# A change to a kernel

A Trainium2 kernel in raw Bass. Each change is traced through the code before it is run; then its result is given, and at the end why.

## The kernel

This version passes the check below. Parts that the changes do not touch are left out, as marked.

~~~python
from contextlib import ExitStack, contextmanager
import concourse.bass as bass
from concourse import mybir
P = 128
LN_EPS = 1e-5
F32 = mybir.dt.float32
U8 = mybir.dt.uint8
F32R = mybir.dt.float32r
BF16 = mybir.dt.bfloat16
ALU = mybir.AluOpType
ACT = mybir.ActivationFunctionType
AX = mybir.AxisListType
@contextmanager
def cleared_semaphores(nc, prefix):
    taken = []
    def sem(name):
        taken.append(nc.alloc_semaphore(f"{prefix}_{name}"))
        return taken[-1]
# ... lines 19 to 40 stand in the diff
    import numpy as np
    r, c = np.arange(P)[:, None], np.arange(P)[None, :]
    joins = [((r // (2 * n) == c // (2 * n)) & ((c // n) % 2 == 1) & ((r // n) % 2 == 0)).astype(np.float32)
             for n in (1, 2, 4, 8, 16, 32, 64)]
    return {"ident": np.eye(P, dtype=np.float32), "upto": (r <= c).astype(np.float32),
            "after": (r > c).astype(np.float32),
            "joins": np.ascontiguousarray(np.stack(joins, 1))}
def decay_mixer(nc, psum, consts, x_in, x_out, w):
    BATCH, N, D = x_in.shape
    KD = D // P
# ... lines 51 to 103 stand in the diff
        s_conv = sem("s_conv")
        s_tap = sem("s_tap")
        s_xc = sem("s_xc")
        s_pdt, s_pv, s_pg, s_pp = sem("s_pdt"), sem("s_pv"), sem("s_pg"), sem("s_pp")
        s_arg = sem("s_arg")
        s_ex = sem("s_ex")
        s_dt = sem("s_dt")
# ... lines 111 to 117 stand in the diff
        s_cd = sem("s_cd")
        s_cexp = sem("s_cexp")
        s_car = sem("s_car")
        s_fin = sem("s_fin")
        s_sig = sem("s_sig")
        s_pm = sem("s_pm")
        s_gm = sem("s_gm")
# ... lines 125 to 382 stand in the diff
    HID = w_gate.shape[1]
    KD = D // P
    TT = 512
    SUB = TT // P
    TILES = ROWS // TT
    R = 4
    BLK = HID // (P * R)
    HALVES = 2
    HB = BLK // HALVES
    STEPS = HALVES * TILES
    W = P * R
    with ExitStack() as ctx:
        def sb(n, shape, dt=F32):
            return ctx.enter_context(nc.sbuf_tensor(f"{name}_{n}", shape, dt))
        sem = ctx.enter_context(cleared_semaphores(nc, name))
        part = nc.dram_tensor(f"{name}_part", (ROWS, D), F32, kind="Internal").ap()
        ident = sb("ident", [P, P])
        mhalf = sb("mhalf", [P, SUB])
# ... lines 401 to 408 left out
        stats = sb("stats", [P, SUB, 6])
        mean2, mean, gap, gap2, var, var_eps = (
            sb(n, [P, SUB]) for n in ("mean2", "mean", "gap", "gap2", "var", "var_eps"))
        rstd = sb("rstd", [P, SUB])
        silu = sb("silu", [P, 2, TT])
# ... lines 414 to 424 left out
        s_x = sem("s_x")
        s_res = sem("s_res")
        s_var = sem("s_var")
        s_half = sem("s_half")
        s_rstd = sem("s_rstd")
        s_ln = sem("s_ln")
        s_xn = sem("s_xn")
        s_tr = sem("s_tr")
        s_xhi = sem("s_xhi")
        s_xlo = sem("s_xlo")
        s_gate = sem("s_gate")
# ... lines 436 to 447 left out
        GATE, UP, DOWN = range(3)
# ... lines 449 to 460 left out
        block = ctx.enter_context(nc.Block())
        @block.sync
        def _(sp):
            def load_piece(q):
                j, kind = pieces[q]
                if q >= 2:
                    sp.wait_ge(s_hi, q - 1)
                    sp.wait_ge(s_lo, q - 1)
                if kind == DOWN:
                    src = w_down.rearrange("(b g r) n -> b g (r n)", g=P, r=R)[j]
                    dst = stage[:, q % 2, :]
                else:
                    src = (w_gate, w_up)[kind].rearrange("(k p) n -> p k n", p=P)[:, :, j * W:(j + 1) * W]
                    dst = stage[:, q % 2, :].rearrange("p (k n) -> p k n", n=W)
                sp.dma_start(dst, src).then_inc(s_piece[q % 2], 16)
            def load_next(t):
                sp.wait_ge(s_xn, SUB * (t + 1))
                sp.dma_start(x_tok[:, :, :], tiles(x_in)[(t + 1) % TILES]).then_inc(s_x, 16)
            def load_sum(t):
                sp.dma_start(x_res[:, :, :], tiles(x_in if t < TILES else part)[t % TILES]).then_inc(s_res, 16)
            def store_sum(t):
                sp.wait_ge(s_sum, SUB * (t + 1))
                sp.dma_start(tiles(part if t < TILES else x_out)[t % TILES], x_res[:, :, :]).then_inc(s_store, 16)
                sp.wait_ge(s_store, 16 * (t + 1))
            def tiles(ap):
                return ap.rearrange("(t s p) d -> t p s d", p=P, s=SUB)
            sp.dma_start(ident[:, :], consts["ident"]).then_inc(s_const, 16)
            sp.dma_start(x_tok[:, :, :], tiles(x_in)[0]).then_inc(s_x, 16)
# ... lines 489 to 504 left out
        def _(pool):
            pool.memset(mhalf[:, :], -0.5).then_inc(s_half, 1)
            pool.wait_ge(s_half, 1)
            def rstd_of(t):
                pool.wait_ge(s_var, t + 1)
                pool.tensor_tensor(rstd[:, :], var[:, :], mhalf[:, :], ALU.pow).then_inc(s_rstd, 1)
            def low_part(q):
                raw, hi, lo = piece(q)
                pool.wait_ge(s_hi, q + 1)
                pool.tensor_tensor(lo, raw, hi, ALU.subtract).then_inc(s_lo, 1)
# ... lines 515 to 526 left out
        def _(act):
            def high_part(q):
                raw, hi, _ = piece(q)
# ... lines 530 to 534 left out
            def to_xT(t):
                for k in range(KD):
                    act.wait_ge(s_tr, KD * t + k + 1)
                    bank = (gate_ps if k < 2 else up_ps)[:, k % 2, :]
# ... lines 539 to 582 left out
        def _(dve):
            LN = SUB + 6
# ... lines 585 to 661 left out
            def transposes(t):
                for i in range(SUB):
                    pe.wait_ge(s_xn, SUB * t + i + 1)
                for k in range(KD):
                    bank = (gate_ps if k < 2 else up_ps)[:, k % 2, :]
                    for i in range(SUB):
                        mm = pe.transpose(bank[:, i * P:(i + 1) * P], xn[:, i, k * P:(k + 1) * P], ident[:, :])
                    mm.then_inc(s_tr, 1)
# ... lines 670 to 730 left out
def delta_mixer(nc, psum, consts, x_in, x_out, w):
    ROWS, D = x_in.shape
    BATCH = 2
    KD = D // P
    SUBS = ROWS // P
    CHUNKS = SUBS // BATCH
    KH = 8
    VH = 16
    PAIRS = CHUNKS // 2
    U = 4
    TAPS = 4
# ... lines 742 to 747 left out
    GROUPS = 4
# ... lines 749 to 751 left out
    with ExitStack() as ctx:
        def sb(n, shape, dt=F32):
            return ctx.enter_context(nc.sbuf_tensor(f"b_{n}", shape, dt))
        sem = ctx.enter_context(cleared_semaphores(nc, "b"))
        ident = sb("ident", [P, P])
        upto = sb("upto", [P, P])
        after = sb("after", [P, P])
# ... lines 759 to 761 left out
        full = sb("full", [P, P])
        joins = sb("joins", [P, len(LEVELS), P])
        new_part = sb("new_part", [P, LV, U * P // 2], U8)
        mhalf = sb("mhalf", [P, U])
# ... lines 766 to 777 left out
        stats = sb("stats", [P, SUBS, 6])
        mean2, mean, gap, gap2, var, var_eps, rstd, mhalf16 = (
            sb(n, [P, SUBS]) for n in ("mean2", "mean", "gap", "gap2", "var", "var_eps", "rstd", "mhalf16"))
        raw = sb("raw", [P, 4, BATCH, HALO + P])
        bank = [t[:, lo:lo + U * P].rearrange("p (u t) -> p u t", t=P) for t in psum for lo in (0, U * P)]
# ... lines 783 to 824 left out
        s_x = [sem(f"x{g}") for g in range(GROUPS)]
        block = ctx.enter_context(nc.Block())
# ... lines 827 to 832 left out
            for tile, src in ((ident, "ident"), (upto, "upto"), (after, "after"),
                              (joins, "joins"), (rows, "rows"), (norm_w, "norm_w"), (w_ba, "w_ba"),
                              (taps_all, "taps")):
# ... lines 836 to 862 left out
            pool.tensor_tensor(rstd[:, :], var[:, :], mhalf16[:, :], ALU.pow).then_inc(s["rstd"], 1)
# ... lines 864 to 866 left out
                pool.sem_inc(s["gate"], 1)
# ... lines 868 to 903 left out
                pool.sem_inc(s["gate"], 1)
# ... lines 905 to 1035 left out
            def project(f, m, n):
                copy_qk_or_v(0, n)
                copy_qk_or_v(1, n)
                first_taps(f, m, n)
                copy_z(f, m, n)
# ... lines 1041 to 1122 left out
            dve.tensor_tensor(var[:, :], var_eps[:, :], gap2[:, :], ALU.add).then_inc(s["var"], 1)
# ... lines 1124 to 1166 left out
            def convolve(f, n, tap):
                for i in range(4):
                    if tap == 1:
                        dve.wait_ge(s["tap"], 4 * n + i + 1)
                    else:
                        dve.wait_ge(s["conv"], 12 * n + 4 * (tap - 2) + i + 1)
                    dve.scalar_tensor_tensor(f.conv[:, i, :, :], raw[:, i, :, tap:tap + P],
                                             taps[:, i, tap:tap + 1], f.conv[:, i, :, :],
                                             ALU.mult, ALU.add).then_inc(s["conv"], 1)
# ... lines 1176 to 1242 left out
                    dve.tensor_copy(f.Tt[0:HP, :, HP:P], f.right[0:HP, :, HP:P]).then_inc(f.s["T"], 1)
# ... lines 1244 to 1268 left out
            def gated(f, m):
                dve.wait_ge(f.s["pod"], m + 1)
                dve.wait_ge(f.s["qss"], U * (m + 1))
                dve.tensor_tensor(f.o[:, :, :], f.right[:, :, :], f.qs[:, :, :], ALU.add).then_inc(f.s["o"], 1)
                dve.wait_ge(f.s["o"], m + 1)
                dve.wait_ge(f.s["zact"], m + 1)
                dve.wait_ge(f.s["pd"], m + 1)
                dve.tensor_tensor(f.xf[:, :, :], f.o[:, :, :], f.z_act[:, :, :], ALU.mult).then_inc(f.s["xf"], 1)
# ... lines 1277 to 1281 left out
            def normalised(f, m):
                dve.wait_ge(f.s["rn"], m + 1)
                dve.tensor_tensor(u4(f.rnq[:, :]), u4(f.rn[:, :]), b4(f.rqs[:, 0:2]), ALU.mult).then_inc(f.s["rnq"], 1)
                dve.wait_ge(f.s["rnq"], m + 1)
                dve.wait_ge(f.s["pd"], m + 1)
                dve.tensor_tensor(f.xn[:, :, :], f.xf[:, :, :],
                                  f.rnq[:, :].rearrange("p (u t) -> p u t", t=1).to_broadcast([P, U, P]), ALU.mult
                                  ).then_inc(f.s["xn"], 1)
            def add_up(f, m, c):
                for b in range(BATCH):
                    dve.wait_ge(f.s["po"], 2 * m + b + 1)
                    dst = acc[:, bass.ds(c + b * CHUNKS, 1), :].rearrange("p c d -> p (c d)")
                    dve.tensor_tensor(dst, dst, flat(f.left if b == 0 else f.right), ALU.add
                                      ).then_inc(f.s["acc"], 1)
# ... lines 1296 to 1373 left out
        def _(pe):
# ... lines 1375 to 1425 left out
            def tokens(f, m):
# ... lines 1427 to 1509 left out
            def project_out(f, m):
                pe.wait_ge(f.s["xnT"], m + 1)
# ... lines 1512 to 1626 left out
def layer_stack(nc, ins, out):
# ... lines 1628 to 1630 left out
    with ExitStack() as ctx:
        psum = [ctx.enter_context(nc.psum_tensor(f"banks_{i}", (P, 1024), F32)) for i in range(4)]
        decay_mixer(nc, psum, ins, ins["x"], x1, ins)
        ffn = (ins["ffn_gate"], ins["ffn_up"], ins["ffn_down"])
        feed_forward(nc, psum, "f1", ins, x1, x2, *ffn)
        delta_mixer(nc, psum, ins, x2, x3, ins)
        feed_forward(nc, psum, "f2", ins, x3, out.rearrange("b n d -> (b n) d"), *ffn)
def _laid_out(i):
    import numpy as np
    heads_a, key_heads = 16, 8
# ... lines 1641 to 1647 stand in the diff
    per_head = [taps[:keys].reshape(key_heads, 1, P, -1), taps[keys:2 * keys].reshape(key_heads, 1, P, -1),
                taps[2 * keys:].reshape(key_heads, 2, P, -1)]
    rows = np.stack([i["L0_attn_b_dt_bias"], i["L0_attn_b_A_log"]])
# ... lines 1651 to 1660 stand in the diff
        "w_ba": ba.transpose(1, 0, 2, 3).reshape(-1, width).T.reshape(tiles, P, -1).transpose(1, 0, 2),
        "b_qkvz": i["L0_attn_b_w_qkvz"].T,
        "b_out": i["L0_attn_b_w_out"].T,
        "taps": np.concatenate(per_head, 1).transpose(2, 0, 1, 3),
    }
def kernel(**inputs):
    import numpy as np
    import concourse.bacc as bacc
    from concourse.bass_utils import run_bass_kernel_spmd
# ... lines 1670 to 1674 left out
    shape = inputs["L0_attn_a_x"].shape
# ... lines 1676 to 1679 left out
~~~

## The check

Each version is built for the chip and then run in the instruction-level simulator with its race detector on. The run must end, and the outputs must be finite and agree with the reference within bounds. A version can fail by a data race, a semaphore race, a deadlock, NaN or inf, wrong values, a read of memory that it has not written, or a refusal by the build. The simulator fills memory that was never written with NaN and refuses most reads of bytes that still belong to an earlier tile.

## Change 1, to the kernel above

~~~diff
--- before.py
+++ after.py
@@ -19,22 +19,28 @@
     yield sem
     nc.clear_and_free_semaphores(taken)
     nc.all_engine_barrier()
+def layer_a_order():
+    import numpy as np
+    heads, head, tiles = 16, 32, 4
+    part = head // (2 * tiles)
+    j, h, half, i = np.meshgrid(np.arange(tiles), np.arange(heads), np.arange(2), np.arange(part), indexing="ij")
+    return (h * head + half * (head // 2) + j * part + i).reshape(-1)
 def layer_a_tables():
     import numpy as np
-    tokens, head = 1024, 32
+    tokens, head, tiles, group = 1024, 32, 4, 8
     inv = (1.0 / 10000.0 ** (np.arange(0, head, 2, dtype=np.float32) / np.float32(head))).astype(np.float32)
     angle = np.arange(tokens, dtype=np.float32)[None, :] * inv[:, None]
-    row = np.arange(P) % (head // 2)
+    row = np.arange(tiles)[None, :] * (group // 2) + (np.arange(P) % (group // 2))[:, None]
     rot = np.zeros((P, P), np.float32)
     for m in range(P):
-        h, e = divmod(m, head)
-        if e < head // 2:
-            rot[h * head + e + head // 2, m] = -1.0
+        h, e = divmod(m, group)
+        if e < group // 2:
+            rot[h * group + e + group // 2, m] = -1.0
         else:
-            rot[h * head + e - head // 2, m] = 1.0
+            rot[h * group + e - group // 2, m] = 1.0
     within = np.ones((P, tokens), np.float32)
     within[:, ::64] = 0.0
-    eye = (np.arange(P)[:, None] % head == np.arange(head)[None, :]).astype(np.float32)
+    eye = (np.arange(P)[:, None] % group == np.arange(group)[None, :]).astype(np.float32)
     return {"ident": np.eye(P, dtype=np.float32), "rot": rot, "cos": np.cos(angle)[row], "sin": np.sin(angle)[row],
             "within": within, "eye_head": eye}
 def layer_b_tables():
@@ -51,53 +57,62 @@
     SUB = N // P
     HALF = N // 2
     TAPS = 4
+    CONV = TAPS - 1
     CH = 64
     NCH = N // CH
+    RMS_EPS = 1e-6
+    LN = SUB + 6
+    EARLY = 6
     with ExitStack() as ctx:
         def sb(n, shape, dt=F32):
             return ctx.enter_context(nc.sbuf_tensor(f"a_{n}", shape, dt))
         sem = ctx.enter_context(cleared_semaphores(nc, "a"))
         ident = sb("ident", [P, P])
         rot = sb("rot", [P, P])
-        cos, sin = sb("cos", [P, N]), sb("sin", [P, N])
+        cos, sin = sb("cos", [P, KD, N]), sb("sin", [P, KD, N])
         within = sb("within", [P, N])
         ones = sb("ones", [P, NCH])
-        mhalf = sb("mhalf", [P, SUB])
+        mhalf = sb("mhalf", [P, 2, SUB])
         w_in = sb("w_in", [P, KD, 3 * D])
         w_out = sb("w_out", [P, KD, D])
-        mix = sb("mix", [P, KD, D])
-        mix_rows = sb("mix_rows", [P, KD, D // 32])
-        eye_head = sb("eye_head", [P, 32])
+        mix = sb("mix", [P, P])
+        mix_rows = sb("mix_rows", [P, 16])
+        eye_head = sb("eye_head", [P, P // 16])
         cols = sb("cols", [P, 3 + TAPS, KD])
         x = sb("x", [P, SUB, D])
         y = sb("y", [P, SUB, D])
         stats = sb("stats", [P, SUB, 6])
-        mean2, mean, gap, gap2, var, var_eps, rstd, msq, msq_eps, rrms = (
-            sb(n, [P, SUB]) for n in ("mean2", "mean", "gap", "gap2", "var", "var_eps", "rstd", "msq", "msq_eps",
-                                      "rrms"))
-        xnT = sb("xnT", [P, KD, TAPS - 1 + N])
+        mean2, gap, gap2, var_sum, var_mean, var = (
+            sb(n, [P, SUB]) for n in ("mean2", "gap", "gap2", "var_sum", "var_mean", "var"))
+        mean, grown, shift = (sb(n, [P, BATCH, SUB]) for n in ("mean", "grown", "shift"))
+        floor = sb("floor", [P, 2, SUB])
+        rs = sb("rs", [P, BATCH, 2, SUB])
+        xnT = sb("xnT", [P, KD, CONV + N])
         xc = sb("xc", [P, KD, N])
         gate = sb("gate", [P, KD, N])
-        final = sb("final", [P, KD, N])
-        arg, ex, dt, dec, decs, grow, fade, fade0, v, va, vb = (
-            sb(n, [P, N]) for n in ("arg", "ex", "dt", "dec", "decs", "grow", "fade", "fade0", "v", "va", "vb"))
+        final = sb("final", [P, 2, N])
+        arg, ex, dt, dec, decs, grow, fade, v, va, vb = (
+            sb(n, [P, N]) for n in ("arg", "ex", "dt", "dec", "decs", "grow", "fade", "v", "va", "vb"))
         cd, cdc, ncd, up, down, seeds, csum, carry = (
             sb(n, [P, NCH]) for n in ("cd", "cdc", "ncd", "up", "down", "seeds", "csum", "carry"))
         ps_dt, ps_v, ps_g, ps_p = banks = psum
+        halves = [slice(0, HALF), slice(HALF, N)]
+        s_first = sem("s_first")
         s_tab = sem("s_tab")
-        s_w = sem("s_w")
+        s_w = [sem(f"s_w{k}") for k in range(KD)]
+        s_cs = [sem(f"s_cs{j}") for j in range(KD)]
+        s_wo = sem("s_wo")
         s_set = sem("s_set")
         s_mix = sem("s_mix")
-        s_x = sem("s_x")
+        s_x = [sem(f"s_x{i}") for i in range(2)]
+        s_xr = sem("s_xr")
         s_ln = sem("s_ln")
         s_var = sem("s_var")
-        s_rstd = sem("s_rstd")
-        s_y = sem("s_y")
-        s_sq = sem("s_sq")
-        s_msq = sem("s_msq")
-        s_rrms = sem("s_rrms")
-        s_xy = sem("s_xy")
+        s_rs = sem("s_rs")
+        s_side = sem("s_side")
+        s_varm = sem("s_varm")
         s_yn = sem("s_yn")
+        s_xs = sem("s_xs")
         s_tr = sem("s_tr")
         s_sc = sem("s_sc")
         s_clip = sem("s_clip")
@@ -111,7 +126,6 @@
         s_dec = sem("s_dec")
         s_exps = sem("s_exps")
         s_v = sem("s_v")
-        s_gate = sem("s_gate")
         s_va = sem("s_va")
         s_vb = sem("s_vb")
         s_cum = sem("s_cum")
@@ -125,258 +139,355 @@
         s_po = sem("s_po")
         s_res = sem("s_res")
         s_store = sem("s_store")
-        LN = SUB + 6
-        CONV = TAPS - 1
+        def out_bank(i):
+            tile = (ps_dt, ps_g, ps_p, ps_v)[i // 2]
+            return tile[:, (i % 2) * HALF:(i % 2 + 1) * HALF]
         block = ctx.enter_context(nc.Block())
         @block.sync
         def _(sp):
             xr = x_in.rearrange("b (s p) d -> b p s d", p=P)
             outr = x_out.rearrange("(b s p) d -> b p s d", p=P, b=BATCH)
-            for s in range(2):
-                part = slice(s * SUB // 2, (s + 1) * SUB // 2)
-                sp.dma_start(x[:, part, :], xr[0, :, part, :]).then_inc(s_x, 16)
-            for tile, src in ((ident, "ident"), (cols, "cols"), (within, "within"), (rot, "rot"),
-                              (cos, "cos"), (sin, "sin"), (mix_rows, "mix_rows"), (eye_head, "eye_head")):
-                full = tile[:, :] if len(tile.shape) == 2 else tile[:, :, :]
-                sp.dma_start(full, w[src] if src in w else consts[src]).then_inc(s_tab, 16)
-            sp.dma_start(w_in[:, :, :], w["a_in"].rearrange("(k p) n -> p k n", p=P)).then_inc(s_w, 16)
-            sp.dma_start(w_out[:, :, :], w["a_out"].rearrange("(k p) n -> p k n", p=P)).then_inc(s_w, 16)
+            parts = [slice(0, SUB // 2), slice(SUB // 2, SUB)]
+            def load_y(b):
+                for part, done in zip(parts, s_x):
+                    sp.dma_start(y[:, part, :], xr[b, :, part, :]).then_inc(done, 16)
+            load_y(0)
+            for tile, src in ((ident, "ident"), (cols, "cols")):
+                sp.dma_start(tile[:], w[src] if src in w else consts[src]).then_inc(s_first, 16)
+            for k in range(KD):
+                sp.dma_start(w_in[:, k, :], w["a_in"][k * P:(k + 1) * P, :]).then_inc(s_w[k], 16)
+            for tile, src in ((rot, "rot"), (within, "within"), (mix_rows, "mix_rows"), (eye_head, "eye_head")):
+                sp.dma_start(tile[:], w[src] if src in w else consts[src]).then_inc(s_tab, 16)
+            for j in range(KD):
+                sp.dma_start(cos[:, j, :], consts["cos"][:, j, :]).then_inc(s_cs[j], 16)
+                sp.dma_start(sin[:, j, :], consts["sin"][:, j, :]).then_inc(s_cs[j], 16)
+                if j == 0:
+                    sp.wait_ge(s_tr, KD)
+                    load_y(1)
+                    sp.dma_start(x[:, :, :], xr[0]).then_inc(s_xr, 16)
+            sp.dma_start(w_out[:, :, :], w["a_out"].rearrange("(k p) n -> p k n", p=P)).then_inc(s_wo, 16)
             for b in range(BATCH):
-                for s in range(2):
-                    part = slice(s * SUB // 2, (s + 1) * SUB // 2)
-                    sp.wait_ge(s_res, SUB * b + (s + 1) * SUB // 2)
+                for part in parts:
+                    sp.wait_ge(s_res, SUB * b + part.stop)
                     sp.dma_start(outr[b][:, part, :], x[:, part, :]).then_inc(s_store, 16)
                 if b < BATCH - 1:
                     sp.wait_ge(s_store, 32 * (b + 1))
-                    for s in range(2):
-                        part = slice(s * SUB // 2, (s + 1) * SUB // 2)
-                        sp.dma_start(x[:, part, :], xr[b + 1, :, part, :]).then_inc(s_x, 16)
+                    sp.dma_start(x[:, :, :], xr[b + 1]).then_inc(s_xr, 16)
             sp.wait_ge(s_store, 32 * BATCH)
         @block.gpsimd
         def _(pool):
-            pool.memset(mhalf[:, :], -0.5).then_inc(s_set, 1)
+            pool.memset(mhalf[:, :, :], -0.5).then_inc(s_set, 1)
             pool.memset(ones[:, :], 1.0).then_inc(s_set, 1)
             pool.memset(carry[:, 0:1], 0.0).then_inc(s_set, 1)
-            pool.memset(xnT[:, :, 0:TAPS - 1], 0.0).then_inc(s_set, 1)
+            pool.memset(xnT[:, :, 0:CONV], 0.0).then_inc(s_set, 1)
             pool.wait_ge(s_set, 4)
-            pool.wait_ge(s_tab, 16 * 8)
-            with pool.Fori(0, BATCH) as b:
-                pool.wait_ge(s_var, b + 1)
-                pool.tensor_tensor(rstd[:, :], var[:, :], mhalf[:, :], ALU.pow).then_inc(s_rstd, 1)
-                pool.wait_ge(s_msq, b + 1)
-                pool.tensor_tensor(rrms[:, :], msq_eps[:, :], mhalf[:, :], ALU.pow).then_inc(s_rrms, 1)
+            def rsqrt_of_variance(b):
+                pool.wait_ge(s_var, 2 * (b + 1))
+                pool.tensor_tensor(rs[:, b, :, :], floor[:, :, :], mhalf[:, :, :], ALU.pow).then_inc(s_rs, 1)
+            rsqrt_of_variance(0)
+            for n in range(BATCH * KD):
+                if n == 0:
+                    rsqrt_of_variance(1)
+                j = n % KD
+                if n < KD:
+                    pool.wait_ge(s_cs[j], 32)
+                pool.wait_ge(s_v, n + 1)
+                pool.wait_ge(s_cum, 3 * n)
+                pool.tensor_tensor(va[:, :], v[:, :], cos[:, j, :], ALU.mult).then_inc(s_va, 1)
+                pool.wait_ge(s_dt, n + 1)
+                pool.wait_ge(s_vb, 2 * n + 2)
+                pool.tensor_tensor(va[:, :], vb[:, :], dt[:, :], ALU.mult).then_inc(s_va, 1)
+        @block.scalar
+        def _(act):
+            def scaled(b, k):
+                act.wait_ge(s_tr, KD * b + k + 1)
+                if b > 0:
+                    act.wait_ge(s_conv, CONV * (KD * (b - 1) + k + 1))
+                act.activation(xnT[:, k, CONV:], (ps_p if b > 0 else banks[k])[:, :], ACT.Copy,
+                               scale=cols[:, 0, k:k + 1]).then_inc(s_sc, 1)
+            def first_tap(b, k):
+                n = b * KD + k
+                act.wait_ge(s_clip, n + 1)
+                act.wait_ge(s_pg, KD * b)
+                act.activation(xc[:, k, :], xnT[:, k, 0:N], ACT.Copy, scale=cols[:, 3, k:k + 1]).then_inc(s_tap, 1)
+            def silu(b, k):
+                n = b * KD + k
+                act.wait_ge(s_conv, CONV * (n + 1))
+                act.activation(xc[:, k, :], xc[:, k, :], ACT.Silu, bias=cols[:, 1, k:k + 1]).then_inc(s_xc, 1)
+            act.wait_ge(s_first, 32)
+            act.wait_ge(s_set, 4)
+            for k in range(KD):
+                scaled(0, k)
+            for k in range(KD):
+                first_tap(0, k)
+            for b in range(BATCH):
+                for k in range(KD):
+                    silu(b, k)
                 for j in range(KD):
                     n = b * KD + j
-                    pool.wait_ge(s_v, n + 1)
-                    pool.wait_ge(s_cum, 3 * n)
-                    pool.tensor_tensor(va[:, :], v[:, :], cos[:, :], ALU.mult).then_inc(s_va, 1)
-                    pool.wait_ge(s_dt, n + 1)
-                    pool.wait_ge(s_vb, 2 * n + 2)
-                    pool.tensor_tensor(va[:, :], vb[:, :], dt[:, :], ALU.mult).then_inc(s_va, 1)
-        @block.scalar
-        def _(act):
-            act.wait_ge(s_tab, 16 * 8)
-            with act.Fori(0, BATCH) as b:
-                for i in range(SUB):
-                    act.wait_ge(s_y, SUB * b + i + 1)
-                    act.wait_ge(s_sq, SUB * b + i)
-                    act.activation(final[:, 0, 0:D], y[:, i, :], ACT.Square,
-                                   accum_out=msq[:, i:i + 1]).then_inc(s_sq, 1)
-                for k in range(KD):
-                    act.wait_ge(s_tr, KD * b + k + 1)
-                    act.activation(xnT[:, k, TAPS - 1:], banks[k][:, :], ACT.Copy,
-                                   scale=cols[:, 0, k:k + 1]).then_inc(s_sc, 1)
-                for k in range(KD):
-                    n = b * KD + k
-                    act.wait_ge(s_clip, n + 1)
-                    act.activation(xc[:, k, :], xnT[:, k, 0:N], ACT.Copy, scale=cols[:, 3, k:k + 1]).then_inc(s_tap, 1)
-                for k in range(KD):
-                    n = b * KD + k
-                    act.wait_ge(s_conv, CONV * (n + 1))
-                    act.activation(xc[:, k, :], xc[:, k, :], ACT.Silu, bias=cols[:, 1, k:k + 1]).then_inc(s_xc, 1)
-                for j in range(KD):
-                    n = b * KD + j
+                    early = {1: (0, 1), 2: (2, 3)}.get(j, ()) if b < BATCH - 1 else ()
                     act.wait_ge(s_arg, n + 1)
                     act.activation(ex[:, :], arg[:, :], ACT.Exp).then_inc(s_ex, 1)
                     act.wait_ge(s_ex, 2 * n + 1)
                     act.activation(ex[:, :], ex[:, :], ACT.Ln, bias=1.0).then_inc(s_ex, 1)
+                    if early:
+                        scaled(b + 1, early[0])
                     act.wait_ge(s_pv, n + 1)
                     act.wait_ge(s_va, 2 * n)
                     act.wait_ge(s_pp, n)
                     act.copy(v[:, :], ps_v[:, :]).then_inc(s_v, 1)
-                    act.wait_ge(s_dec, 3 * n + 3)
-                    act.activation(grow[:, :], decs[:, :], ACT.Exp, scale=-1.0).then_inc(s_exps, 1)
-                    act.activation(fade0[:, :], decs[:, :], ACT.Exp).then_inc(s_exps, 1)
+                    if early:
+                        scaled(b + 1, early[1])
+                    act.wait_ge(s_dec, 2 * n + 2)
+                    act.wait_ge(s_fin, 2 * n)
+                    act.activation(grow[:, :], dec[:, :], ACT.Exp, scale=-1.0).then_inc(s_exps, 1)
                     act.activation(fade[:, :], dec[:, :], ACT.Exp).then_inc(s_exps, 1)
                     act.wait_ge(s_cd, 3 * n + 3)
                     act.activation(up[:, :], ncd[:, :], ACT.Exp, scale=-1.0).then_inc(s_cexp, 1)
                     act.activation(down[:, :], ncd[:, :], ACT.Exp).then_inc(s_cexp, 1)
                     act.wait_ge(s_pg, n + 1)
                     act.wait_ge(s_po, SUB * b)
-                    act.copy(gate[:, j, :], ps_g[:, :]).then_inc(s_gate, 1)
-                act.wait_ge(s_gate, KD * (b + 1))
-                for j in range(KD):
-                    act.activation(gate[:, j, :], gate[:, j, :], ACT.Sigmoid).then_inc(s_sig, 1)
+                    act.activation(gate[:, j, :], ps_g[:, :], ACT.Sigmoid).then_inc(s_sig, 1)
+                if b < BATCH - 1:
+                    for k in range(KD):
+                        first_tap(b + 1, k)
         @block.vector
         def _(dve):
-            dve.wait_ge(s_tab, 16 * 8)
-            dve.wait_ge(s_set, 4)
-            for k in range(KD):
-                dve.tensor_tensor(mix[:, k, :].rearrange("p (m e) -> p m e", e=32),
-                                  mix_rows[:, k, :].rearrange("p (m e) -> p m e", e=1).to_broadcast([P, D // 32, 32]),
-                                  eye_head[:, :].rearrange("p (m e) -> p m e", m=1).to_broadcast([P, D // 32, 32]),
-                                  ALU.mult).then_inc(s_mix, 1)
-            with dve.Fori(0, BATCH) as b:
-                dve.wait_ge(s_x, 32 * (b + 1))
+            def statistics(b):
+                c = LN * b
                 for i in range(SUB):
-                    dve.bn_stats(stats[:, i, :], x[:, i, :]).then_inc(s_ln, 1)
-                c = LN * b + SUB
-                dve.wait_ge(s_ln, c)
+                    if i % (SUB // 2) == 0:
+                        dve.wait_ge(s_x[i // (SUB // 2)], 16 * (b + 1))
+                    dve.bn_stats(stats[:, i, :], y[:, i, :]).then_inc(s_ln, 1)
+                dve.wait_ge(s_ln, c + SUB)
                 dve.tensor_tensor(mean2[:, :], stats[:, :, 1], stats[:, :, 4], ALU.add).then_inc(s_ln, 1)
                 dve.tensor_tensor(gap[:, :], stats[:, :, 1], stats[:, :, 4], ALU.subtract).then_inc(s_ln, 1)
-                dve.tensor_tensor(var[:, :], stats[:, :, 2], stats[:, :, 5], ALU.add).then_inc(s_ln, 1)
-                dve.wait_ge(s_ln, c + 3)
-                dve.tensor_scalar(mean[:, :], mean2[:, :], 0.5, None, ALU.mult).then_inc(s_ln, 1)
+                dve.tensor_tensor(var_sum[:, :], stats[:, :, 2], stats[:, :, 5], ALU.add).then_inc(s_ln, 1)
+                dve.wait_ge(s_ln, c + SUB + 3)
+                dve.tensor_scalar(mean[:, b, :], mean2[:, :], 0.5, None, ALU.mult).then_inc(s_ln, 1)
                 dve.scalar_tensor_tensor(gap2[:, :], gap[:, :], 0.25, gap[:, :], ALU.mult, ALU.mult).then_inc(s_ln, 1)
-                dve.tensor_scalar(var_eps[:, :], var[:, :], 1.0 / D, LN_EPS, ALU.mult, ALU.add).then_inc(s_ln, 1)
-                dve.wait_ge(s_ln, c + 6)
-                dve.tensor_tensor(var[:, :], var_eps[:, :], gap2[:, :], ALU.add).then_inc(s_var, 1)
-                dve.wait_ge(s_tr, KD * b)
-                dve.wait_ge(s_rstd, b + 1)
+                dve.tensor_scalar(var_mean[:, :], var_sum[:, :], 1.0 / D, None, ALU.mult).then_inc(s_ln, 1)
+                dve.wait_ge(s_ln, c + SUB + 6)
+                dve.tensor_tensor(var[:, :], var_mean[:, :], gap2[:, :], ALU.add).then_inc(s_varm, 1)
+                dve.wait_ge(s_varm, b + 1)
+                dve.tensor_scalar(floor[:, 0, :], var[:, :], LN_EPS, None, ALU.add).then_inc(s_var, 1)
+                dve.tensor_scalar(floor[:, 1, :], var[:, :], 1.0 + RMS_EPS, RMS_EPS * LN_EPS, ALU.mult, ALU.add
+                                  ).then_inc(s_var, 1)
+            def normalised(b):
+                dve.wait_ge(s_rs, b + 1)
                 for i in range(SUB):
-                    dve.tensor_scalar(y[:, i, :], x[:, i, :], mean[:, i:i + 1], rstd[:, i:i + 1],
-                                      ALU.subtract, ALU.mult).then_inc(s_y, 1)
-                dve.wait_ge(s_y, SUB * (b + 1))
+                    dve.tensor_scalar(y[:, i, :], y[:, i, :], mean[:, b, i:i + 1], rs[:, b, 1, i:i + 1],
+                                      ALU.subtract, ALU.mult).then_inc(s_yn, 1)
+            def residual_terms(b):
+                dve.tensor_scalar(grown[:, b, :], rs[:, b, 0, :], 1.0, None, ALU.add).then_inc(s_side, 1)
+                dve.scalar_tensor_tensor(shift[:, b, :], mean[:, b, :], -1.0, rs[:, b, 0, :], ALU.mult, ALU.mult
+                                         ).then_inc(s_side, 1)
+            def residual(b):
+                dve.wait_ge(s_side, 2 * (b + 1))
+                dve.wait_ge(s_xr, 16 * (b + 1))
                 for i in range(SUB):
-                    dve.tensor_tensor(x[:, i, :], x[:, i, :], y[:, i, :], ALU.add).then_inc(s_xy, 1)
-                dve.wait_ge(s_sq, SUB * (b + 1))
-                dve.tensor_scalar(msq_eps[:, :], msq[:, :], 1.0 / D, 1e-6, ALU.mult, ALU.add).then_inc(s_msq, 1)
-                dve.wait_ge(s_xy, SUB * (b + 1))
-                dve.wait_ge(s_rrms, b + 1)
-                for i in range(SUB):
-                    dve.tensor_scalar(y[:, i, :], y[:, i, :], rrms[:, i:i + 1], None, ALU.mult).then_inc(s_yn, 1)
-                def clip(k):
-                    xk = xnT[:, k, TAPS - 1:]
-                    dve.wait_ge(s_sc, b * KD + k + 1)
-                    dve.tensor_scalar(xk, xk, -60000.0, 60000.0, ALU.max, ALU.min).then_inc(s_clip, 1)
-                clip(0)
-                for k in range(KD):
-                    n = b * KD + k
-                    if k + 1 < KD:
-                        clip(k + 1)
-                    dve.wait_ge(s_tap, n + 1)
-                    for tap in range(1, TAPS):
-                        if tap > 1:
-                            dve.wait_ge(s_conv, CONV * n + tap - 1)
-                        dve.scalar_tensor_tensor(xc[:, k, :], xnT[:, k, tap:tap + N], cols[:, 3 + tap, k:k + 1],
-                                                 xc[:, k, :], ALU.mult, ALU.add).then_inc(s_conv, 1)
+                    dve.tensor_scalar(x[:, i, :], x[:, i, :], grown[:, b, i:i + 1], shift[:, b, i:i + 1],
+                                      ALU.mult, ALU.add).then_inc(s_xs, 1)
+            def clip(b, k):
+                xk = xnT[:, k, CONV:]
+                dve.wait_ge(s_sc, b * KD + k + 1)
+                dve.tensor_scalar(xk, xk, -60000.0, 60000.0, ALU.max, ALU.min).then_inc(s_clip, 1)
+            def convolve(b, k):
+                n = b * KD + k
+                dve.wait_ge(s_tap, n + 1)
+                for tap in range(1, TAPS):
+                    if tap > 1:
+                        dve.wait_ge(s_conv, CONV * n + tap - 1)
+                    dve.scalar_tensor_tensor(xc[:, k, :], xnT[:, k, tap:tap + N], cols[:, 3 + tap, k:k + 1],
+                                             xc[:, k, :], ALU.mult, ALU.add).then_inc(s_conv, 1)
+            def gated(b, m):
+                n = b * KD + m
+                dve.wait_ge(s_sig, n + 1)
+                dve.wait_ge(s_pm, n + 1)
+                dve.tensor_tensor(gate[:, m, :], ps_v[:, :], gate[:, m, :], ALU.mult).then_inc(s_gm, 1)
+            def add_up(b, tiles):
+                dve.wait_ge(s_xs, SUB * (b + 1))
+                for i in tiles:
+                    dve.wait_ge(s_po, SUB * b + i + 1)
+                    dve.tensor_tensor(x[:, i, :], x[:, i, :], out_bank(i), ALU.add).then_inc(s_res, 1)
+            def scan(b, j):
+                n = b * KD + j
+                dve.wait_ge(s_pdt, n + 1)
+                dve.tensor_scalar(arg[:, :], ps_dt[:, :], cols[:, 2, j:j + 1], 20.0, ALU.add, ALU.min).then_inc(s_arg, 1)
+                if b < BATCH - 1 and j == 0:
+                    normalised(b + 1)
+                    residual_terms(b)
+                    residual_terms(b + 1)
+                if j == 1:
+                    residual(b)
+                if b < BATCH - 1 and j > 1:
+                    clip(b + 1, 2 * j - 4)
+                    clip(b + 1, 2 * j - 3)
+                dve.wait_ge(s_ex, 2 * n + 2)
+                dve.wait_ge(s_va, 2 * n)
+                dve.tensor_scalar(dt[:, :], ex[:, :], 0.001, 2.0, ALU.max, ALU.min).then_inc(s_dt, 1)
+                dve.wait_ge(s_dt, n + 1)
+                dve.tensor_tensor_scan(decs[:, :], within[:, :], dt[:, :], 0.0, ALU.mult, ALU.subtract).then_inc(s_dec, 1)
+                dve.wait_ge(s_dec, 2 * n + 1)
+                dve.tensor_scalar(dec[:, :], decs[:, :], -20.0, 0.0, ALU.max, ALU.min).then_inc(s_dec, 1)
+                dve.wait_ge(s_dec, 2 * n + 2)
+                dve.tensor_tensor_scan(cd[:, :], ones[:, :], dec[:, CH - 1:N:CH], 0.0, ALU.mult, ALU.add).then_inc(s_cd, 1)
+                dve.wait_ge(s_cd, 3 * n + 1)
+                dve.tensor_scalar(cdc[:, :], cd[:, :], -80.0, 0.0, ALU.max, ALU.min).then_inc(s_cd, 1)
+                dve.wait_ge(s_cd, 3 * n + 2)
+                dve.tensor_scalar(ncd[:, :], cdc[:, :], cdc[:, 0:1], -20.0, ALU.subtract, ALU.max).then_inc(s_cd, 1)
+                dve.wait_ge(s_pp, n + 1)
+                dve.wait_ge(s_cs[j], 32)
+                dve.tensor_tensor(vb[:, :], ps_p[:, :], sin[:, j, :], ALU.mult).then_inc(s_vb, 1)
+                dve.wait_ge(s_vb, 2 * n + 1)
+                dve.wait_ge(s_va, 2 * n + 1)
+                dve.tensor_tensor(vb[:, :], vb[:, :], va[:, :], ALU.add).then_inc(s_vb, 1)
+                if j > 0:
+                    gated(b, j - 1)
+                dve.wait_ge(s_exps, 2 * n + 2)
+                dve.wait_ge(s_va, 2 * n + 2)
+                dve.tensor_tensor(vb[:, :], grow[:, :], va[:, :], ALU.mult).then_inc(s_cum, 1)
+                dve.wait_ge(s_cum, 3 * n + 1)
+                dve.tensor_tensor_scan(grow[:, :], within[:, :], vb[:, :], 0.0, ALU.mult, ALU.add).then_inc(s_cum, 1)
+                dve.wait_ge(s_cum, 3 * n + 2)
+                if n >= 2:
+                    dve.wait_ge(s_pm, n - 1)
+                out = final[:, j % 2, :]
+                dve.tensor_tensor(out, fade[:, :], grow[:, :], ALU.mult).then_inc(s_cum, 1)
+                dve.wait_ge(s_cum, 3 * n + 3)
+                dve.wait_ge(s_cexp, 2 * n + 2)
+                dve.tensor_tensor(seeds[:, :], out[:, CH - 1:N:CH], up[:, :], ALU.mult).then_inc(s_car, 1)
+                dve.wait_ge(s_car, 3 * n + 1)
+                dve.tensor_tensor_scan(csum[:, :], ones[:, :], seeds[:, :], 0.0, ALU.mult, ALU.add).then_inc(s_car, 1)
+                dve.wait_ge(s_car, 3 * n + 2)
+                dve.tensor_tensor(carry[:, 1:], csum[:, :NCH - 1], down[:, 1:], ALU.mult).then_inc(s_car, 1)
+                dve.wait_ge(s_car, 3 * n + 3)
+                dve.tensor_tensor(vb[:, :].rearrange("p (c t) -> p c t", t=CH),
+                                  fade[:, :].rearrange("p (c t) -> p c t", t=CH),
+                                  carry[:, :].rearrange("p (c t) -> p c t", t=1).to_broadcast([P, NCH, CH]),
+                                  ALU.mult).then_inc(s_fin, 1)
+                dve.wait_ge(s_fin, 2 * n + 1)
+                dve.tensor_tensor(out, out, vb[:, :], ALU.add).then_inc(s_fin, 1)
+                dve.wait_ge(s_fin, 2 * n + 2)
+            statistics(0)
+            normalised(0)
+            dve.wait_ge(s_first, 32)
+            dve.wait_ge(s_set, 4)
+            clip(0, 0)
+            for k in range(KD):
+                if k + 1 < KD:
+                    clip(0, k + 1)
+                convolve(0, k)
+            statistics(1)
+            dve.wait_ge(s_tab, 64)
+            dve.tensor_tensor(mix[:, :].rearrange("p (m e) -> p m e", m=16),
+                              mix_rows[:, :].rearrange("p (m e) -> p m e", e=1).to_broadcast([P, 16, P // 16]),
+                              eye_head[:, :].rearrange("p (m e) -> p m e", m=1).to_broadcast([P, 16, P // 16]),
+                              ALU.mult).then_inc(s_mix, 1)
+            for b in range(BATCH):
                 for j in range(KD):
-                    n = b * KD + j
-                    dve.wait_ge(s_pdt, n + 1)
-                    dve.tensor_scalar(arg[:, :], ps_dt[:, :], cols[:, 2, j:j + 1], 20.0,
-                                      ALU.add, ALU.min).then_inc(s_arg, 1)
-                    dve.wait_ge(s_ex, 2 * n + 2)
-                    dve.wait_ge(s_va, 2 * n)
-                    dve.tensor_scalar(dt[:, :], ex[:, :], 0.001, 2.0, ALU.max, ALU.min).then_inc(s_dt, 1)
-                    dve.wait_ge(s_dt, n + 1)
-                    dve.tensor_tensor_scan(decs[:, :], within[:, :], dt[:, :], 0.0,
-                                           ALU.mult, ALU.subtract).then_inc(s_dec, 1)
-                    dve.wait_ge(s_dec, 3 * n + 1)
-                    dve.tensor_scalar(dec[:, :], decs[:, :], -20.0, 0.0, ALU.max, ALU.min).then_inc(s_dec, 1)
-                    dve.wait_ge(s_dec, 3 * n + 2)
-                    dch = dec[:, :].rearrange("p (c t) -> p c t", t=CH)
-                    dve.tensor_tensor(decs[:, :].rearrange("p (c t) -> p c t", t=CH), dch,
-                                      dch[:, :, 0:1].to_broadcast([P, NCH, CH]), ALU.subtract).then_inc(s_dec, 1)
-                    dve.tensor_tensor_scan(cd[:, :], ones[:, :], dec[:, CH - 1:N:CH], 0.0,
-                                           ALU.mult, ALU.add).then_inc(s_cd, 1)
-                    dve.wait_ge(s_cd, 3 * n + 1)
-                    dve.tensor_scalar(cdc[:, :], cd[:, :], -80.0, 0.0, ALU.max, ALU.min).then_inc(s_cd, 1)
-                    dve.wait_ge(s_cd, 3 * n + 2)
-                    dve.tensor_scalar(ncd[:, :], cdc[:, :], cdc[:, 0:1], -20.0,
-                                      ALU.subtract, ALU.max).then_inc(s_cd, 1)
-                    dve.wait_ge(s_pp, n + 1)
-                    dve.tensor_tensor(vb[:, :], ps_p[:, :], sin[:, :], ALU.mult).then_inc(s_vb, 1)
-                    dve.wait_ge(s_vb, 2 * n + 1)
-                    dve.wait_ge(s_va, 2 * n + 1)
-                    dve.tensor_tensor(vb[:, :], vb[:, :], va[:, :], ALU.add).then_inc(s_vb, 1)
-                    dve.wait_ge(s_exps, 3 * n + 3)
-                    dve.wait_ge(s_va, 2 * n + 2)
-                    dve.tensor_tensor(vb[:, :], grow[:, :], va[:, :], ALU.mult).then_inc(s_cum, 1)
-                    dve.wait_ge(s_cum, 3 * n + 1)
-                    dve.tensor_tensor_scan(grow[:, :], within[:, :], vb[:, :], 0.0, ALU.mult, ALU.add).then_inc(s_cum, 1)
-                    dve.wait_ge(s_cum, 3 * n + 2)
-                    dve.tensor_tensor(final[:, j, :], fade0[:, :], grow[:, :], ALU.mult).then_inc(s_cum, 1)
-                    dve.wait_ge(s_cum, 3 * n + 3)
-                    dve.wait_ge(s_cexp, 2 * n + 2)
-                    dve.tensor_tensor(seeds[:, :], final[:, j, CH - 1:N:CH], up[:, :], ALU.mult).then_inc(s_car, 1)
-                    dve.wait_ge(s_car, 3 * n + 1)
-                    dve.tensor_tensor_scan(csum[:, :], ones[:, :], seeds[:, :], 0.0, ALU.mult, ALU.add).then_inc(s_car, 1)
-                    dve.wait_ge(s_car, 3 * n + 2)
-                    dve.tensor_tensor(carry[:, 1:], csum[:, :NCH - 1], down[:, 1:], ALU.mult).then_inc(s_car, 1)
-                    dve.wait_ge(s_car, 3 * n + 3)
-                    dve.tensor_tensor(vb[:, :].rearrange("p (c t) -> p c t", t=CH),
-                                      fade[:, :].rearrange("p (c t) -> p c t", t=CH),
-                                      carry[:, :].rearrange("p (c t) -> p c t", t=1).to_broadcast([P, NCH, CH]),
-                                      ALU.mult).then_inc(s_fin, 1)
-                    dve.wait_ge(s_fin, 2 * n + 1)
-                    dve.tensor_tensor(final[:, j, :], final[:, j, :], vb[:, :], ALU.add).then_inc(s_fin, 1)
-                    dve.wait_ge(s_fin, 2 * n + 2)
-                for m in range(KD):
-                    dve.wait_ge(s_sig, KD * b + m + 1)
-                    dve.wait_ge(s_pm, KD * b + m + 1)
-                    dve.tensor_tensor(gate[:, m, :], banks[m][:, :], gate[:, m, :], ALU.mult).then_inc(s_gm, 1)
-                for i in range(SUB):
-                    dve.wait_ge(s_po, SUB * b + i + 1)
-                    bank = banks[i // 2][:, (i % 2) * HALF:(i % 2 + 1) * HALF]
-                    dve.tensor_tensor(x[:, i, :], x[:, i, :], bank, ALU.add).then_inc(s_res, 1)
-                dve.wait_ge(s_res, SUB * (b + 1))
+                    scan(b, j)
+                gated(b, KD - 1)
+                if b < BATCH - 1:
+                    convolve(b + 1, 0)
+                    add_up(b, range(EARLY))
+                    convolve(b + 1, 1)
+                    add_up(b, range(EARLY, SUB))
+                    for k in range(2, KD):
+                        convolve(b + 1, k)
+                else:
+                    add_up(b, range(SUB))
+            dve.wait_ge(s_res, SUB * BATCH)
         @block.tensor
         def _(pe):
-            halves = [slice(0, HALF), slice(HALF, N)]
+            def weights(group, j, k):
+                return w_in[:, k, group * D + j * P:group * D + (j + 1) * P]
             def project(bank, group, j, done):
                 for hs in halves:
                     for k in range(KD):
-                        mm = pe.matmul(bank[:, hs], w_in[:, k, group * D + j * P:group * D + (j + 1) * P],
-                                       xc[:, k, hs], start=(k == 0), stop=(k == KD - 1))
+                        mm = pe.matmul(bank[:, hs], weights(group, j, k), xc[:, k, hs], start=(k == 0), stop=(k == KD - 1))
                 mm.then_inc(done, 1)
-            pe.wait_ge(s_tab, 16 * 8)
-            pe.wait_ge(s_w, 32)
-            pe.wait_ge(s_mix, KD)
-            with pe.Fori(0, BATCH) as b:
+            def project_first(b):
+                for k in range(KD):
+                    pe.wait_ge(s_xc, KD * b + k + 1)
+                    pe.wait_ge(s_w[k], 16)
+                    for group, (bank, done) in enumerate(((ps_dt, s_pdt), (ps_v, s_pv), (ps_g, s_pg))):
+                        for hs in halves:
+                            mm = pe.matmul(bank[:, hs], weights(group, 0, k), xc[:, k, hs],
+                                           start=(k == 0), stop=(k == KD - 1))
+                        if k == KD - 1:
+                            mm.then_inc(done, 1)
+            def transposes(b, k, n):
+                pe.wait_ge(s_vb, 2 * n - 1)
+                pe.wait_ge(s_yn, SUB * (b + 1))
+                pe.wait_ge(s_sc, KD * b + k)
+                for i in range(SUB):
+                    mm = pe.transpose(ps_p[:, i * P:(i + 1) * P], y[:, i, k * P:(k + 1) * P], ident[:, :])
+                mm.then_inc(s_tr, 1)
+            def rotated(n):
+                pe.wait_ge(s_v, n + 1)
+                pe.wait_ge(s_vb, 2 * n)
+                pe.wait_ge(s_tab, 64)
+                for hs in halves:
+                    mm = pe.matmul(ps_p[:, hs], rot[:, :], v[:, hs], start=True, stop=True)
+                mm.then_inc(s_pp, 1)
+            def mixed(n):
+                pe.wait_ge(s_mix, 1)
+                pe.wait_ge(s_fin, 2 * (n + 1))
+                for hs in halves:
+                    mm = pe.matmul(ps_v[:, hs], mix[:, :], final[:, n % 2, hs], start=True, stop=True)
+                mm.then_inc(s_pm, 1)
+            def out_part(i, k):
+                return pe.matmul(out_bank(i), gate[:, k, i * P:(i + 1) * P], w_out[:, k, :],
+                                 start=(k == 0), stop=(k == KD - 1))
+            pe.wait_ge(s_first, 32)
+            for i in range(SUB):
+                pe.wait_ge(s_yn, i + 1)
+                for k in range(KD):
+                    mm = pe.transpose(banks[k][:, i * P:(i + 1) * P], y[:, i, k * P:(k + 1) * P], ident[:, :])
+                    if i == SUB - 1:
+                        mm.then_inc(s_tr, 1)
+            pe.wait_ge(s_sc, KD)
+            for b in range(BATCH):
                 pe.wait_ge(s_res, SUB * b)
-                pe.wait_ge(s_yn, SUB * (b + 1))
-                for k in range(KD):
-                    for i in range(SUB):
-                        mm = pe.transpose(banks[k][:, i * P:(i + 1) * P], y[:, i, k * P:(k + 1) * P], ident[:, :])
-                    mm.then_inc(s_tr, 1)
-                pe.wait_ge(s_xc, KD * (b + 1))
                 for j in range(KD):
                     n = b * KD + j
-                    pe.wait_ge(s_arg, n)
-                    project(ps_dt, 0, j, s_pdt)
-                    pe.wait_ge(s_v, n)
-                    project(ps_v, 1, j, s_pv)
-                    pe.wait_ge(s_gate, n)
-                    project(ps_g, 2, j, s_pg)
-                    pe.wait_ge(s_v, n + 1)
-                    pe.wait_ge(s_vb, 2 * n)
-                    for hs in halves:
-                        mm = pe.matmul(ps_p[:, hs], rot[:, :], v[:, hs], start=True, stop=True)
-                    mm.then_inc(s_pp, 1)
-                pe.wait_ge(s_gate, KD * (b + 1))
-                pe.wait_ge(s_fin, 2 * KD * (b + 1))
-                for m in range(KD):
-                    for hs in halves:
-                        for k in range(KD):
-                            mm = pe.matmul(banks[m][:, hs], mix[:, k, m * P:(m + 1) * P], final[:, k, hs],
-                                           start=(k == 0), stop=(k == KD - 1))
-                    mm.then_inc(s_pm, 1)
-                pe.wait_ge(s_gm, KD * (b + 1))
-                for i in range(SUB):
-                    bank = banks[i // 2][:, (i % 2) * HALF:(i % 2 + 1) * HALF]
+                    early = {1: (0, 1), 2: (2, 3)}.get(j, ()) if b < BATCH - 1 else ()
+                    if j == 0:
+                        project_first(b)
+                    else:
+                        pe.wait_ge(s_arg, n)
+                        project(ps_dt, 0, j, s_pdt)
+                        if early:
+                            transposes(b + 1, early[0], n)
+                        pe.wait_ge(s_v, n)
+                        pe.wait_ge(s_gm, n - 1)
+                        project(ps_v, 1, j, s_pv)
+                        if early:
+                            transposes(b + 1, early[1], n)
+                        pe.wait_ge(s_sig, n)
+                        project(ps_g, 2, j, s_pg)
+                    if early:
+                        pe.wait_ge(s_sc, KD * (b + 1) + early[1] + 1)
+                    rotated(n)
+                    if j > 0:
+                        mixed(n - 1)
+                n = KD * (b + 1)
+                pe.wait_ge(s_wo, 16)
+                pe.wait_ge(s_arg, n)
+                pe.wait_ge(s_sig, n)
+                pe.wait_ge(s_vb, 2 * n - 1)
+                for k in range(KD - 1):
+                    pe.wait_ge(s_gm, n - KD + k + 1)
+                    for i in range(EARLY):
+                        out_part(i, k)
+                mixed(n - 1)
+                pe.wait_ge(s_gm, n)
+                for i in range(EARLY):
+                    out_part(i, KD - 1).then_inc(s_po, 1)
+                for i in range(EARLY, SUB):
                     for k in range(KD):
-                        mm = pe.matmul(bank, gate[:, k, i * P:(i + 1) * P], w_out[:, k, :],
-                                       start=(k == 0), stop=(k == KD - 1))
+                        mm = out_part(i, k)
                     mm.then_inc(s_po, 1)
 def feed_forward(nc, psum, name, consts, x_in, x_out, w_gate, w_up, w_down):
     ROWS, D = x_in.shape
@@ -1641,7 +1752,9 @@
     width = i["L0_attn_a_in_proj_w"].shape[1]
     tiles = width // P
     column = lambda a: a.reshape(tiles, P, -1)
-    cols = np.concatenate([column(i[f"L0_attn_a_{n}"]) for n in ("norm_scale", "conv_b", "dt_bias", "conv_w")], 2)
+    order = layer_a_order()
+    cols = np.concatenate([column(i["L0_attn_a_norm_scale"]), column(i["L0_attn_a_conv_b"]),
+                           column(i["L0_attn_a_dt_bias"][order]), column(i["L0_attn_a_conv_w"])], 2)
     ba = i["L0_attn_b_w_ba"].reshape(key_heads, 2, 2, width)
     taps = i["L0_attn_b_conv_w"]
     keys = key_heads * P
@@ -1651,10 +1764,9 @@
     return {
         "x": i["L0_attn_a_x"],
         "cols": cols.transpose(1, 2, 0),
-        "mix_rows": np.repeat(i["L0_attn_a_head_mix"], width // heads_a, axis=0).reshape(tiles, P, heads_a)
-        .transpose(1, 0, 2),
-        "a_in": i["L0_attn_a_in_proj_w"].T,
-        "a_out": i["L0_attn_a_out_proj_w"].T,
+        "mix_rows": np.repeat(i["L0_attn_a_head_mix"], P // heads_a, axis=0),
+        "a_in": i["L0_attn_a_in_proj_w"].reshape(3, width, width)[:, order].reshape(3 * width, width).T,
+        "a_out": i["L0_attn_a_out_proj_w"][:, order].T,
         "ffn_gate": i["L0_ffn_w_gate"], "ffn_up": i["L0_ffn_w_up"], "ffn_down": i["L0_ffn_w_down"],
         "rows": np.broadcast_to(rows[None], (P, *rows.shape)),
         "norm_w": i["L0_attn_b_norm_weight"].reshape(P, 1),
~~~

### Trace

**Step 1. The diff, hunk by hunk.**
- Tables: `layer_a_order` is added. `row`, `rot` and `eye_head` use groups of 8, so cos and sin become [128, 4, 1024].
- Buffers: cos and sin gain KD; mix is [P,P]; final has 2 slots; `fade0`, `var_eps`, `msq` and others go; `grown`, `shift`, `floor`, `rs` come.
- Semaphores: `s_w[k]`, `s_cs[j]`, `s_x[i]`, `s_first`, `s_wo`, `s_xr`, `s_rs`, `s_side`, `s_varm`, `s_xs` come; `s_gate`, `s_y`, `s_sq`, `s_msq` and others go.
- SP: y is loaded directly, x is loaded for the residual only, loads are split.
- Pool: two `rsqrt_of_variance` calls, cos by j.
- ACT, DVE, PE: `Fori` is unrolled; batch 1's norm, transposes and clips move into batch 0's scans; mix is per tile; out projection is partly early.
- Host: in-projection rows, `dt_bias` and out-projection columns are permuted.

**Step 2. Does the permutation keep the mathematics?** Tile j holds, for each head h, half and i, channel h*32 + half*16 + 4j + i. At position p, p%4 = i, and `row` = 4j + i is the rotary frequency. The partner is 4 places away in a group of 8, as `rot` has it. Head mixing joins the same channel across heads, so position e of 8 meets only e within one tile; `mix` = mix_rows[p,m]*eye_head[p,e] is that 128x128 matrix, broadcast as [128,16,8]. All three groups of `a_in`, `dt_bias` and `a_out` carry `order`; norm scale and conv index input channels and stay. `dt_bias[order]` needs a flat 512-entry bias, whose declared shape is not printed.

**Step 3. Does the norm algebra hold?** Old: mean(y²) = var/(var+eps), then +1e-6. The product of both reciprocal roots is (var(1+1e-6)+1e-6·eps)^-0.5, whose base is `floor[:,1]`. The residual x + LN(x) = x(1+r) − mean·r, the `grown` and `shift` pair. Old grow and fade0 were relative to the chunk's first decay; now both are absolute, and their product is the same. `dec` is held to [-20,0], so grow is at most e^20 ≈ 4.9e8: finite in fp32.

**Step 4. Space.** Tables 1024 + 32768 + 4096; ones and mhalf 128; weights 24576 + 8192; mix, rows, eye, cols 720; x and y 32768; statistics 768; xnT 16432; xc and gate 32768; final 8192; ten rows 40960; eight small 512. Total 203904 bytes against about 208 KiB. It fits, about 8,900 spare.

**Step 5. y and x.** `load_y(1)` overwrites y after `sp.wait_ge(s_tr, KD)`; the four increments come from the last transposes i=7, after all reads, and the MATMULs complete in program order. `s_x` gets its second 16 only after DVE passed its first. `statistics(1)` waits 32, and overwrites `floor` after `s_rs` ≥ 1, passed in `normalised(0)`. `s_ln` runs 8, 11, 14, then 22, 25, 28: every producer is awaited. x: the first load waits for nothing before it; `residual(0)` waits 16; the second load follows `s_store` ≥ 32, and `residual(1)` waits 32. `add_up` waits `s_xs` 8 or 16.

**Step 6. ps_p, shared by rotation and early transposes.** b=0, j=1, n=1: `transposes(1,0,1)` waits `s_vb` ≥ 1, DVE's read of rotation 0. ACT's `scaled(1,0)` waits `s_tr` ≥ 5; the next transposes wait `s_sc` ≥ 5; `rotated(1)` comes after `s_sc` ≥ 6. At j=2: `s_vb` ≥ 3, `s_sc` ≥ 6, then 7, then 8. Could ACT and DVE read ps_p together? No: DVE's read needs `s_pp` ≥ n+1, which follows those `s_sc` waits.

**Step 7. Does that circle deadlock?** n=1: ACT Exp and Ln need `s_arg` 2, from `project` dt. PE transposes k=0 need `s_yn` 16, given inside `scan(0,0)` after `s_rs` 2; pool does that rsqrt at n=0 before waiting on v. ACT `scaled(1,0)`, v copy (`s_pv` 2, PE needs `s_sc`-free `s_v` 1), `scaled(1,1)` after `s_tr` 6. PE then needs `s_sig` 1, given in ACT's n=0 turn. DVE's `clip(1,0)` and `clip(1,1)` at j=2 need `s_sc` 6, given at ACT's j=1; those at j=3 need 8, given at j=2. No cycle.

**Step 8. ps_v, shared by v and mix.** At j=1 `rotated(1)` has waited `s_v` ≥ 2, so `mixed(0)` overwrites a copied v. `gated(0,0)` reads after `s_pm` 1. At j=2 project v waits `s_gm` ≥ 1; j=3 waits 2. The last `mixed(3)` follows `s_gm` ≥ 3 (k=2 of the early loop). final's slot n%2: DVE waits `s_pm` ≥ n−1, so mix n−2 has read it. In `scan(0,1)`, `gated(0,0)` needs `mixed(0)`, which needs `s_fin` 2 from scan 0: already met.

**Step 9. Early out projection.** Tiles 0–5 go to ps_dt, ps_g, ps_p, one 2 KiB bank each. Six groups are open at once; as the Trainium skill says of PSUM, a `first_mm` clears only its own bank, so none harms another. `s_arg` 4, `s_sig` 4 and `s_vb` 7 close the last reads of those banks. Tiles 6 and 7 use ps_v after `s_gm` 4. `add_up` reads finished banks while PE writes others. Batch 1 begins after `s_res` ≥ 8. `project_first` likewise opens six groups in six banks.

**Step 10. xnT, xc, gate and the small rows.** `scaled(1,k)` waits `s_conv` 3(k+1), the last tap's read. `first_tap(1,k)` waits `s_clip` and `s_pg` 4, after all projections read xc. `convolve(1,k)` waits `s_tap` 5..8. Sigmoid into gate waits `s_po` 8b. grow and fade are rewritten after `s_fin` 2n; dec and ncd after `s_exps` and `s_cexp`; dt after `s_va` 2n; va after `s_cum` 3n and `s_vb` 2n+2.

**Step 11. End of batch 0.** DVE `convolve(1,0)` needs ACT's taps, which ACT issues after its fourth sigmoid; PE has `s_gm` 4 from `gated(0,3)` before it, so `s_po` arrives. Then `silu` b=1 needs `s_conv` 15..24, all issued. No circle.

**Step 12. Semaphore sharing and loads.** `s_first` 32, `s_tab` 64 and each `s_cs` 32 are awaited only at their full totals, so the skill's warning on two DMAs sharing one semaphore does not bite. `s_store` is awaited at 32 and 64, both pairs complete. Every counter has one incrementing engine, and each last increment is awaited before the clear. Pool touches no PSUM operand; pairs of pointer scalars are both fp32.

**Step 13. Weighing.** No fault was met. The riskiest new access is the early transpose into ps_p between rotations, closed by `pe.wait_ge(s_vb, 2 * n - 1)` before and `pe.wait_ge(s_sc, KD * (b + 1) + early[1] + 1)` after. The remaining doubt is host shapes and omitted lines. The forecast is that the version passes.

Verdict before the run: it passes the check (chance of passing: 88 in 100).

### Result

The version passed the check. It also gave the right result on a Trainium2 chip.

## Why change 1 passed

A near version failed with a semaphore race:

~~~text
SemaphoreRace: PE (I-950) waits for semaphore $102 a_s_w >= 16, which can be met by SP (I-56) (incremented it to 16) and also by SP (I-59) (incremented it to 64): on hardware the wait may pass after either.
~~~

From that version to this one:

~~~diff
--- before.py
+++ after.py
@@ -100,5 +100,5 @@
         s_first = sem("s_first")
         s_tab = sem("s_tab")
-        s_w = sem("s_w")
+        s_w = [sem(f"s_w{k}") for k in range(KD)]
         s_cs = [sem(f"s_cs{j}") for j in range(KD)]
         s_wo = sem("s_wo")
@@ -111,4 +111,5 @@
         s_rs = sem("s_rs")
         s_side = sem("s_side")
+        s_varm = sem("s_varm")
         s_yn = sem("s_yn")
         s_xs = sem("s_xs")
@@ -155,5 +156,5 @@
                 sp.dma_start(tile[:], w[src] if src in w else consts[src]).then_inc(s_first, 16)
             for k in range(KD):
-                sp.dma_start(w_in[:, k, :], w["a_in"][k * P:(k + 1) * P, :]).then_inc(s_w, 16)
+                sp.dma_start(w_in[:, k, :], w["a_in"][k * P:(k + 1) * P, :]).then_inc(s_w[k], 16)
             for tile, src in ((rot, "rot"), (within, "within"), (mix_rows, "mix_rows"), (eye_head, "eye_head")):
                 sp.dma_start(tile[:], w[src] if src in w else consts[src]).then_inc(s_tab, 16)
@@ -268,6 +269,6 @@
                 dve.tensor_scalar(var_mean[:, :], var_sum[:, :], 1.0 / D, None, ALU.mult).then_inc(s_ln, 1)
                 dve.wait_ge(s_ln, c + SUB + 6)
-                dve.tensor_tensor(var[:, :], var_mean[:, :], gap2[:, :], ALU.add).then_inc(s_side, 1)
-                dve.wait_ge(s_side, 3 * b + 1)
+                dve.tensor_tensor(var[:, :], var_mean[:, :], gap2[:, :], ALU.add).then_inc(s_varm, 1)
+                dve.wait_ge(s_varm, b + 1)
                 dve.tensor_scalar(floor[:, 0, :], var[:, :], LN_EPS, None, ALU.add).then_inc(s_var, 1)
                 dve.tensor_scalar(floor[:, 1, :], var[:, :], 1.0 + RMS_EPS, RMS_EPS * LN_EPS, ALU.mult, ALU.add
@@ -283,5 +284,5 @@
                                          ).then_inc(s_side, 1)
             def residual(b):
-                dve.wait_ge(s_side, 3 * (b + 1))
+                dve.wait_ge(s_side, 2 * (b + 1))
                 dve.wait_ge(s_xr, 16 * (b + 1))
                 for i in range(SUB):
@@ -410,5 +411,5 @@
                 for k in range(KD):
                     pe.wait_ge(s_xc, KD * b + k + 1)
-                    pe.wait_ge(s_w, 16 * (k + 1))
+                    pe.wait_ge(s_w[k], 16)
                     for group, (bank, done) in enumerate(((ps_dt, s_pdt), (ps_v, s_pv), (ps_g, s_pg))):
                         for hs in halves:
~~~

The place most easily broken is the split load of `w_in`. SP issues four DMAs, one per k, while PE starts on row block k after `pe.wait_ge(s_w[k], 16)`. Each semaphore receives one increment of 16, so only that block's DMA can meet the wait.

The near version put all four on `s_w` and waited `16 * (k + 1)`. Its message says PE's wait for 16 can be met by SP (I-56), incrementing to 16, and also by SP (I-59), incrementing to 64. The Trainium skill's DMA page states the rule: a DMA's increment comes from engines that finish independently, so with two in flight on one semaphore, part of another's count can fill an earlier threshold. It asks for one semaphore per in-flight slot. The kernel before the change waited once for the total, 32.

The other differing lines remove a second fault, not run. `statistics(1)` precedes both `residual_terms` calls on DVE, so `s_side` would stand at 2 while `3 * b + 1` asks for 4: a hang. `s_varm` with `b + 1` asks for 2, which its own increments reach. The passing version has neither fault.

The trace in hindsight. The forecast was right, but the risk the near run shows was not closed by name. Step 12 applied the right rule, quoting `s_first` 32, `s_tab` 64 and `s_cs` 32 as full totals; it left out `s_w[k]`, the only weights in `decay_mixer` awaited piece by piece, and no step tests `s_varm`.

Step 5 has a false clause: "the first load waits for nothing before it". On SP the first load of x follows `sp.wait_ge(s_tr, KD)`, so it is issued after `s_tr` reaches 4. The conclusion on x stands.

Step 4's sum recounts to 203904 bytes. The pass settles step 2's doubt, the flat shape of `dt_bias` in `dt_bias[order]`, which rests on unprinted input shapes.

To carry over. When one load is split into several DMAs whose consumer waits piece by piece, check that each piece in flight has its own semaphore; a shared count is sound when awaited at its full total, or when every increment that the wait does not count is ordered after the wait or after the increments that it counts.
